# Rebalancing engine work across a two-layer graph attention kernel: first layer norm, encoder denominators and bias, second layer norm pipelining, output staging

A Trainium2 kernel in Tile, reviewed for correctness before it was run.

## The reference

~~~python
import numpy as np
import jax
import jax.numpy as jnp
def _softmax(x, axis=-1):
    return jax.nn.softmax(x, axis=axis)
def _gelu(x):
    return jax.nn.gelu(x, approximate=True)
def _silu(x):
    return jax.nn.silu(x)
def _sigmoid(x):
    return jax.nn.sigmoid(x)
def _layernorm(x, axis=-1, eps=1e-5):
    m = jnp.mean(x, axis=axis, keepdims=True)
    v = jnp.var(x, axis=axis, keepdims=True)
    return (x - m) / jnp.sqrt(v + eps)
def _scatter_add(tgt, idx, src, axis=0):
    return tgt.at[idx].add(src)
def _segment_sum(src, seg, n):
    return jax.ops.segment_sum(src, seg, n)
kernel_name = 'mk_adj_preln_d2_adj_512_a88942'
def setup_inputs(seed: int = 0):
    np.random.seed(seed)
    _w = jnp.asarray
    def _rec_inputs():
        import jax
        import jax.numpy as jnp
        _gk = jax.random.key(seed)
        x = -0.001003 + 1 * jax.random.normal(jax.random.fold_in(_gk, 1), (4096, 512), jnp.float32)
        _w = (1.0 + jnp.arange(4096, dtype=jnp.float32)) ** -0.5
        _w = _w / _w.mean()
        _pij = jnp.clip(0.0078125 * _w[:, None] * _w[None, :], 0.0, 1.0)
        _a = jax.random.uniform(jax.random.fold_in(_gk, 2), (4096, 4096)) < _pij
        _a = jnp.logical_or(_a, jnp.eye(4096, dtype=bool))
        _af = _a.astype(jnp.float32)
        adj = _af
        return x, adj
    x, adj = _rec_inputs()
    def _L0_gnn_setup():
        import jax, jax.numpy as jnp
        import numpy as np
        N, F, H = (3072, 512, 4)
        D = F // H
        ALPHA = 0.5
        EPS = 1e-06
        def _batchnorm(x, gamma, beta):
            m = jnp.mean(x, axis=0)
            v = jnp.var(x, axis=0)
            return (x - m) * jax.lax.rsqrt(v + EPS) * gamma + beta
        def _masked_softmax(scores, mask):
            s = jnp.where(mask, scores, -jnp.inf)
            att = jax.nn.softmax(s, axis=-1)
            return jnp.where(mask, att, 0.0)
        def _mlp_block(x, Wm, bm, g, b):
            h = jax.nn.elu(x @ Wm.T + bm) + x
            return _batchnorm(h, g, b)
        key = jax.random.key(seed)
        ks = jax.random.split(key, 12)
        X = jax.random.normal(ks[0], (N, F), dtype=jnp.float32)
        eye = jnp.eye(N, dtype=jnp.float32)
        local = (jax.random.uniform(ks[1], (N, N)) < 32.0 / N).astype(jnp.float32)
        local = jnp.clip(local + eye, 0.0, 1.0)
        longr = (jax.random.uniform(ks[2], (N, N)) < 16.0 / N).astype(jnp.float32)
        longr = jnp.clip(longr + eye, 0.0, 1.0)
        W = jax.random.normal(ks[3], (H, D, D), dtype=jnp.float32) * 0.1
        V = jax.random.normal(ks[4], (H, 2, D, 1), dtype=jnp.float32) * 0.1
        return {'X': X, 'local_pattern': local, 'long_range_pattern': longr, 'W': W, 'V': V, 'enc_bn_gamma': jnp.ones((F,), jnp.float32), 'enc_bn_beta': jnp.zeros((F,), jnp.float32), 'enc_mlp_W': jax.random.normal(ks[5], (F, F), dtype=jnp.float32) * 0.02, 'enc_mlp_b': jnp.zeros((F,), jnp.float32), 'enc_mlp_bn_gamma': jnp.ones((F,), jnp.float32), 'enc_mlp_bn_beta': jnp.zeros((F,), jnp.float32), 'dec_mlp_W': jax.random.normal(ks[6], (F, F), dtype=jnp.float32) * 0.02, 'dec_mlp_b': jnp.zeros((F,), jnp.float32), 'dec_mlp_bn_gamma': jnp.ones((F,), jnp.float32), 'dec_mlp_bn_beta': jnp.zeros((F,), jnp.float32)}
    _L0_gnn_all = _L0_gnn_setup()
    _L0_gnn_in = {k: v for k, v in _L0_gnn_all.items() if k in ('W', 'V', 'enc_bn_gamma', 'enc_bn_beta', 'enc_mlp_W', 'enc_mlp_b', 'enc_mlp_bn_gamma', 'enc_mlp_bn_beta', 'dec_mlp_W', 'dec_mlp_b', 'dec_mlp_bn_gamma', 'dec_mlp_bn_beta', )}
    del _L0_gnn_all
    def _L1_gnn_setup():
        import jax, jax.numpy as jnp
        import numpy as np
        N, F, H, FO = (4096, 512, 4, 128)
        NEG_INF = -10000000000.0
        LRELU_ALPHA = 0.2
        key = jax.random.key(seed)
        k_x, k_a, k_w, k_as, k_an = jax.random.split(key, 5)
        X = jax.random.normal(k_x, (N, F), dtype=jnp.float32)
        A = (jax.random.uniform(k_a, (N, N)) < 0.01).astype(jnp.float32)
        A = jnp.minimum(A + jnp.eye(N, dtype=jnp.float32), 1.0)
        W = jax.random.normal(k_w, (H, F, FO), dtype=jnp.float32) * 0.05
        b = jnp.zeros((H, FO), dtype=jnp.float32)
        a_self = jax.random.normal(k_as, (H, FO), dtype=jnp.float32) * 0.05
        a_neigh = jax.random.normal(k_an, (H, FO), dtype=jnp.float32) * 0.05
        return {'X': X, 'A': A, 'W': W, 'b': b, 'a_self': a_self, 'a_neigh': a_neigh}
    _L1_gnn_all = _L1_gnn_setup()
    _L1_gnn_in = {k: v for k, v in _L1_gnn_all.items() if k in ('W', 'b', 'a_self', 'a_neigh', )}
    del _L1_gnn_all
    return {
        "x": x,
        "adj": adj,
        "L0_gnn_W": _L0_gnn_in["W"],
        "L0_gnn_V": _L0_gnn_in["V"],
        "L0_gnn_enc_bn_gamma": _L0_gnn_in["enc_bn_gamma"],
        "L0_gnn_enc_bn_beta": _L0_gnn_in["enc_bn_beta"],
        "L0_gnn_enc_mlp_W": _L0_gnn_in["enc_mlp_W"],
        "L0_gnn_enc_mlp_b": _L0_gnn_in["enc_mlp_b"],
        "L0_gnn_enc_mlp_bn_gamma": _L0_gnn_in["enc_mlp_bn_gamma"],
        "L0_gnn_enc_mlp_bn_beta": _L0_gnn_in["enc_mlp_bn_beta"],
        "L0_gnn_dec_mlp_W": _L0_gnn_in["dec_mlp_W"],
        "L0_gnn_dec_mlp_b": _L0_gnn_in["dec_mlp_b"],
        "L0_gnn_dec_mlp_bn_gamma": _L0_gnn_in["dec_mlp_bn_gamma"],
        "L0_gnn_dec_mlp_bn_beta": _L0_gnn_in["dec_mlp_bn_beta"],
        "L1_gnn_W": _L1_gnn_in["W"],
        "L1_gnn_b": _L1_gnn_in["b"],
        "L1_gnn_a_self": _L1_gnn_in["a_self"],
        "L1_gnn_a_neigh": _L1_gnn_in["a_neigh"],
    }
def reference(x, adj, L0_gnn_W, L0_gnn_V, L0_gnn_enc_bn_gamma, L0_gnn_enc_bn_beta, L0_gnn_enc_mlp_W, L0_gnn_enc_mlp_b, L0_gnn_enc_mlp_bn_gamma, L0_gnn_enc_mlp_bn_beta, L0_gnn_dec_mlp_W, L0_gnn_dec_mlp_b, L0_gnn_dec_mlp_bn_gamma, L0_gnn_dec_mlp_bn_beta, L1_gnn_W, L1_gnn_b, L1_gnn_a_self, L1_gnn_a_neigh):
    import jax
    import jax.numpy as jnp
    def _L0_gnn_ref(X, local_pattern, long_range_pattern, W, V, enc_bn_gamma, enc_bn_beta, enc_mlp_W, enc_mlp_b, enc_mlp_bn_gamma, enc_mlp_bn_beta, dec_mlp_W, dec_mlp_b, dec_mlp_bn_gamma, dec_mlp_bn_beta):
        import jax, jax.numpy as jnp
        import numpy as np
        N, F, H = (3072, 512, 4)
        D = F // H
        ALPHA = 0.5
        EPS = 1e-06
        def _batchnorm(x, gamma, beta):
            m = jnp.mean(x, axis=0)
            v = jnp.var(x, axis=0)
            return (x - m) * jax.lax.rsqrt(v + EPS) * gamma + beta
        def _masked_softmax(scores, mask):
            s = jnp.where(mask, scores, -jnp.inf)
            att = jax.nn.softmax(s, axis=-1)
            return jnp.where(mask, att, 0.0)
        def _mlp_block(x, Wm, bm, g, b):
            h = jax.nn.elu(x @ Wm.T + bm) + x
            return _batchnorm(h, g, b)
        n = X.shape[0]
        Xh = X.reshape(n, H, D).transpose(1, 0, 2)
        Xw = jnp.einsum('hnd,hde->hne', Xh, W)
        f1 = jnp.einsum('hnd,hd->hn', Xw, V[:, 0, :, 0])
        f2 = jnp.einsum('hnd,hd->hn', Xw, V[:, 1, :, 0])
        sig = jax.nn.sigmoid(f1[:, :, None] + f2[:, None, :])
        lmask = (local_pattern != 0)[None]
        gmask = (long_range_pattern != 0)[None]
        local_att = _masked_softmax(local_pattern[None] * sig, lmask)
        long_att = _masked_softmax(long_range_pattern[None] * sig, gmask)
        att = ALPHA * long_att + (1.0 - ALPHA) * local_att
        Xa = jnp.einsum('hij,hjd->hid', att, Xw)
        Xc = Xa.transpose(1, 0, 2).reshape(n, F)
        Xn = _batchnorm(Xc, enc_bn_gamma, enc_bn_beta)
        emb = _mlp_block(Xn, enc_mlp_W, enc_mlp_b, enc_mlp_bn_gamma, enc_mlp_bn_beta)
        Yh = emb.reshape(n, H, D).transpose(1, 0, 2)
        Y = jnp.einsum('hij,hjd->hid', att, Yh)
        Y = jnp.einsum('hnd,hed->hne', Y, W)
        Yc = Y.transpose(1, 0, 2).reshape(n, F)
        Yc = jax.nn.elu(Yc)
        out = _mlp_block(Yc, dec_mlp_W, dec_mlp_b, dec_mlp_bn_gamma, dec_mlp_bn_beta)
        return out
    def _L1_gnn_ref(X, A, W, b, a_self, a_neigh):
        import jax, jax.numpy as jnp
        import numpy as np
        N, F, H, FO = (4096, 512, 4, 128)
        NEG_INF = -10000000000.0
        LRELU_ALPHA = 0.2
        feats = jnp.einsum('nf,hfo->hno', X, W)
        e_s = jnp.einsum('hno,ho->hn', feats, a_self)
        e_n = jnp.einsum('hno,ho->hn', feats, a_neigh)
        logits = e_s[:, :, None] + e_n[:, None, :]
        logits = jnp.where(logits > 0, logits, LRELU_ALPHA * logits)
        logits = logits + NEG_INF * (1.0 - A)[None, :, :]
        attn = jax.nn.softmax(logits, axis=-1)
        out = jnp.einsum('hnm,hmo->hno', attn, feats)
        out = out + b[:, None, :]
        out = jnp.transpose(out, (1, 0, 2)).reshape(X.shape[0], -1)
        return jax.nn.relu(out)
    h = jnp.maximum(_layernorm(x, axis=-1), 0.0)
    x = x + _L0_gnn_ref(h, adj, adj, L0_gnn_W, L0_gnn_V, L0_gnn_enc_bn_gamma, L0_gnn_enc_bn_beta, L0_gnn_enc_mlp_W, L0_gnn_enc_mlp_b, L0_gnn_enc_mlp_bn_gamma, L0_gnn_enc_mlp_bn_beta, L0_gnn_dec_mlp_W, L0_gnn_dec_mlp_b, L0_gnn_dec_mlp_bn_gamma, L0_gnn_dec_mlp_bn_beta)
    h = jnp.maximum(_layernorm(x, axis=-1), 0.0)
    x = x + _L1_gnn_ref(h, adj, L1_gnn_W, L1_gnn_b, L1_gnn_a_self, L1_gnn_a_neigh)
    return x
~~~

## The kernel before

This version passed the check below.

~~~python
from contextlib import ExitStack
import concourse.bass as bass
import concourse.tile as tile
from concourse import mybir
from concourse.masks import make_identity
from concourse._compat import with_exitstack
FP = mybir.dt.float32
U8 = mybir.dt.uint8
AF = mybir.ActivationFunctionType
ALU = mybir.AluOpType
AX = mybir.AxisListType
PSUM = bass.MemoryType.PSUM
DRAM = bass.MemoryType.DRAM
N, F, H, D, P = 4096, 512, 4, 128, 128
IB = 512
NIB = N // IB
NJ = N // P
C = IB // P
TB = 2048
NTB = N // TB
SB = TB // IB
MG = 8
DX = D + 2
BN_EPS = 1e-6
LN_EPS = 1e-5
TINY = 1e-30
G_MAX = 75.0
ENC_FIRST = (), (5, 6, 8, 9, 19, 20, 21, 22)
ENC = (1, 4, 6, 9, 12, 14, 17, 20, 22, 24), (10, 11, 13, 15)
GAT = (1, 3, 5, 7, 9, 11, 13, 15, 17, 19, 21, 24), (10, 12)
ONES = 4
EP = 2
VECS = [
    "enc_bn_gamma", "enc_bn_beta", "enc_mlp_b", "enc_mlp_bn_gamma", "enc_mlp_bn_beta",
    "dec_mlp_b", "dec_mlp_bn_gamma", "dec_mlp_bn_beta", "b",
]
@with_exitstack
def kernel_body(ctx, tc, x, xT, adjT, w0, w0T, v0, wencT, wdecT, vecs, w1, w1T, a1, outT):
    nc = tc.nc
    consts = ctx.enter_context(tc.tile_pool(name="consts", bufs=1))
    dram = ctx.enter_context(tc.tile_pool(name="dram", bufs=1, space=DRAM))
    psum = ctx.enter_context(tc.tile_pool(name="psum", bufs=7, space=PSUM))
    psum1 = ctx.enter_context(tc.tile_pool(name="psum1", bufs=1, space=PSUM))
    big = ctx.enter_context(tc.tile_pool(name="big", bufs=1))
    R = [big.tile([P, N], FP, name=f"R{i}") for i in range(5)]
    w = big.tile([P, C, F], FP, name="w")
    def nodes(r, ib):
        return r[:, ib * IB:(ib + 1) * IB]
    def block(r, j):
        return r[:, j * D:(j + 1) * D]
    def bank():
        return psum.tile([P, IB], FP, name="ps")
    def bank1():
        return psum1.tile([P, IB], FP, name="den")
    ident = consts.tile([P, P], FP, name="ident")
    make_identity(nc, ident)
    ones = consts.tile([P, P], FP, name="ones")
    nc.gpsimd.memset(ones, 1.0)
    w0Ts = consts.tile([P, H, D], FP, name="w0Ts")
    nc.scalar.dma_start(w0Ts, w0T)
    vec = consts.tile([P, len(VECS), 4], FP, name="vec")
    nc.scalar.dma_start(vec, vecs)
    def vec_of(name):
        return vec[:, VECS.index(name), :]
    score = consts.tile([P, NIB, 2, H, C], FP, name="score")
    jcol = consts.tile([P, NIB, H, C], FP, name="jcol")
    jcol2 = consts.tile([P, NIB, H, C], FP, name="jcol2")
    nq = consts.tile([P, NIB, H, C], FP, name="nq")
    def column(t, j, h):
        return t[:, j // C, h, j % C:j % C + 1]
    def scores_of(ib, c, k):
        return score[:, ib, :, 2 * k:2 * k + 2, c].rearrange("p s h -> p h s")
    wa = consts.tile([P, C, H, 2], FP, name="wa")
    ssum = consts.tile([P, H], FP, name="ssum")
    mbc = consts.tile([P, H], FP, name="mbc")
    st_att = consts.tile([P, C, NIB, 6], FP, name="st_att")
    st_mlp = consts.tile([P, C, NIB, 6], FP, name="st_mlp")
    coefs = consts.tile([P, 4, C], FP, name="coefs")
    bias = consts.tile([P, C], FP, name="bias")
    rows = [dram.tile([H, IB], FP, name=f"rows{i}") for i in range(NIB)]
    rows1 = [dram.tile([H, IB], FP, name=f"rows1_{i}") for i in range(NIB)]
    dens = [[dram.tile([SB, IB], FP, name=f"dens{h}_{t}") for t in range(NTB)] for h in range(H)]
    rinvs = [[dram.tile([1, TB], FP, name=f"rinvs{h}_{t}") for t in range(NTB)] for h in range(H)]
    ekeep = [[[dram.tile([P, TB], FP, name=f"ekeep{h}_{t}_{k}") for k in range(NJ // 4)] for t in range(NTB)]
             for h in range(H)]
    dacc = [[dram.tile([P, TB], FP, name=f"dacc{n}_{k}") for k in range(2)] for n in range(2)]
    masks = [[dram.tile([MG * P, TB], U8, name=f"mask{t}_{g}") for g in range(NJ // MG)] for t in range(NTB)]
    def everywhere(d, row, lo, n):
        return bass.AP(tensor=d.tensor, offset=d.offset + row * d.shape[-1] + lo, ap=[[0, P], [1, n]])
    def rsqrt(dst, var, eps):
        nc.vector.tensor_scalar_add(dst, var, eps)
        nc.scalar.activation(dst, dst, AF.Sqrt)
        nc.vector.reciprocal(dst, dst)
    def bn_coefs(st, gamma, beta, a, b, lo, hi):
        mv = consts.tile([P, C, 2], FP, name="bmv", bufs=2)
        for fb in range(lo, hi):
            nc.vector.bn_aggr(mv[:, fb, :], st[:, fb].rearrange("p c s -> p (c s)"))
        a, b, mv = a[:, lo:hi], b[:, lo:hi], mv[:, lo:hi]
        rsqrt(a, mv[:, :, 1], BN_EPS)
        nc.vector.tensor_mul(a, a, vec_of(gamma)[:, lo:hi])
        nc.vector.tensor_mul(b, mv[:, :, 0], a)
        nc.vector.tensor_sub(b, vec_of(beta)[:, lo:hi], b)
    def heads_of(pv):
        return pv[:, 0:2 * DX].rearrange("p (h x) -> p h x", x=DX)
    def store_rows(work, dst, ib):
        pr = bank1()
        nc.tensor.transpose(pr[0:H * C, 0:P], score[:, ib, 0].rearrange("p h c -> p (h c)"), ident)
        fr = work.tile([H * C, P], FP, name="fr")
        nc.vector.tensor_copy(fr, pr[0:H * C, 0:P])
        return nc.sync.dma_start(dst.rearrange("h (c p) -> (h c) p", p=P), fr)
    def load_row(rowb, rowsd, h, tb):
        for s in range(SB):
            nc.sync.dma_start(rowb[:, s * IB:(s + 1) * IB], everywhere(rowsd[tb * SB + s], h, 0, IB))
        return rowb
    def attention(what, keep, pools, weights, values, rowsd, out, finish, ebufs, modes=None, invert=None,
                  kept=None, rowprep=None, sums=None, halfway=None, row0=None):
        spool, made = pools, 0
        if invert is not None:
            acc = spool.tile([P, TB], FP, name="acc") if sums is None else sums
        def weight_tile():
            nonlocal made
            made += 1
            if made % (EP + ebufs) < EP:
                return keep.tile([P, TB], FP, name="e", tag="ek", bufs=EP)
            return spool.tile([P, TB], FP, name="e", bufs=ebufs)
        def denominators(h, tb, den):
            dsb = spool.tile([P, IB], FP, name="dsb")
            nc.scalar.copy(dsb, den)
            nc.gpsimd.dma_start(dens[h][tb], dsb[0:P:32, :])
            dcol = spool.tile([P, TB // P], FP, name="dcol", bufs=2)
            nc.gpsimd.dma_start(dcol, dens[h][tb].rearrange("s (q k) -> (s q) k", k=TB // P))
            return dcol
        def invert_them(h, tb, dcol):
            nc.vector.tensor_scalar(dcol, dcol, invert[0], None, invert[1])
            nc.vector.reciprocal(dcol, dcol)
            nc.gpsimd.dma_start(rinvs[h][tb].rearrange("o (p k) -> (o p) k", k=TB // P), dcol)
        def spread(h, tb, s):
            rb = spool.tile([P, IB], FP, name="rb", bufs=2)
            nc.gpsimd.dma_start(rb, everywhere(rinvs[h][tb], 0, s * IB, IB))
            return rb
        def at(j, f):
            later.setdefault(j, []).append(f)
        def ending(h, tb, outs):
            rbs = {}
            for s, o in enumerate(outs):
                at(4 + 3 * s, lambda s=s: rbs.update({s: spread(h, tb, s)}))
                for k, f in enumerate(finish):
                    at(6 + 3 * s + 2 * k, lambda f=f, s=s, o=o: f(spool, h, tb, s, o, rbs[s], False))
        later = {}
        for h in range(H):
            for tb in range(NTB):
                last = (h, tb) == (H - 1, NTB - 1)
                moved, by_ones = modes(h * NTB + tb) if modes is not None else ((), ())
                if row0 is not None and h + tb == 0:
                    rowb = row0
                else:
                    rowb = load_row(keep.tile([P, TB], FP, name="rowb", bufs=2), rowsd, h, tb)
                if rowprep is not None:
                    rowprep(rowb, h)
                if invert is not None:
                    den = bank1()
                    begun = False
                def add_to_den(t, stop=False):
                    nonlocal begun
                    for s in range(SB):
                        nc.tensor.matmul(den[s * 32:(s + 1) * 32, :], ones[:, 0:32], t[:, s * IB:(s + 1) * IB],
                                         start=not begun, stop=stop)
                    begun = True
                po = [bank() for _ in range(SB)]
                first, held, back, stores = True, [], [], []
                dram_sums = dacc[tb]
                for j in range(NJ):
                    for f in later.pop(j, []):
                        f()
                    if last and halfway is not None and j == NJ // 2:
                        halfway()
                    if moved and j == NJ - 2:
                        for d in dram_sums:
                            back.append(weight_tile())
                            nc.gpsimd.dma_start(back[-1], d)
                    e = weight_tile()
                    store = j % 4 == 3 and kept is not None
                    if store and kept == "read":
                        nc.sync.dma_start(e, ekeep[h][tb][j // 4])
                    else:
                        a = keep.tile([P, TB], U8, name="a", bufs=5)
                        nc.sync.dma_start(a, masks[tb][j // MG][(j % MG) * P:(j % MG + 1) * P, :])
                        weights(e, rowb, a, j, h)
                        for k, t in stores:
                            nc.scalar.dma_start(ekeep[h][tb][k], t)
                        stores = [(j // 4, e)] if store else []
                    for s in range(SB):
                        nc.tensor.matmul(po[s], block(values[h], j), e[:, s * IB:(s + 1) * IB],
                                         start=(j == 0), stop=(j == NJ - 1))
                    if invert is None:
                        continue
                    if j in moved:
                        k = moved.index(j)
                        if k < 2:
                            nc.gpsimd.dma_start(dram_sums[k], e)
                        else:
                            nc.gpsimd.dma_start(dram_sums[k % 2], e, accum_op=ALU.add)
                    elif j in by_ones:
                        held.append(e)
                        if len(held) == ONES or j == by_ones[-1]:
                            for t in held:
                                add_to_den(t)
                            held = []
                    elif first:
                        nc.vector.tensor_copy(acc, e)
                        first = False
                    else:
                        nc.vector.tensor_add(acc, acc, e)
                for k, t in stores:
                    nc.scalar.dma_start(ekeep[h][tb][k], t)
                if invert is not None:
                    for t in back:
                        add_to_den(t)
                    add_to_den(acc, True)
                outs = [out(spool, h, tb, s, po[s]) for s in range(SB)]
                if last and invert is not None:
                    inv = spool.tile([P, IB], FP, name="dsb")
                    nc.vector.tensor_scalar(inv, den, invert[0], None, invert[1])
                    nc.vector.reciprocal(inv, inv)
                    if kept is not None:
                        nc.gpsimd.dma_start(rinvs[h][tb].rearrange("o (s i) -> (o s) i", i=IB), inv[0:P:32, :])
                    for s, o in enumerate(outs):
                        rb = bank()
                        nc.tensor.matmul(rb, ident[:, 32 * s:32 * s + 1].to_broadcast([P, P]), inv,
                                         start=True, stop=True)
                        for f in finish:
                            f(spool, h, tb, s, o, rb, True)
                    continue
                if last:
                    for s, o in enumerate(outs):
                        rb = spread(h, tb, s)
                        for f in finish:
                            f(spool, h, tb, s, o, rb, True)
                    continue
                if invert is not None:
                    dcol = denominators(h, tb, den)
                    at(3, lambda h=h, tb=tb, d=dcol: invert_them(h, tb, d))
                ending(h, tb, outs)
    def tanh_weights(e, rowb, a, j, h):
        nc.scalar.activation(e, rowb, AF.Tanh, bias=column(score[:, :, 1], j, h), scale=0.5)
        nc.scalar.activation(e, e, AF.Exp, scale=0.5)
        nc.vector.tensor_mul(e, e, a)
    def multiply(o, rb, last):
        (nc.vector if last else nc.gpsimd).tensor_mul(o, o, rb)
    a_att, b_att, a_mlp, b_mlp = (coefs[:, k, :] for k in range(4))
    with tc.tile_pool(name="keep", bufs=1) as keep:
        with tc.tile_pool(name="f_small", bufs=1) as small, tc.tile_pool(name="f_work", bufs=2) as work:
            xs, loads = [], []
            w0x = small.tile([P, H, DX], FP, name="w0x")
            v0s = small.tile([P, H, 2], FP, name="v0s")
            nc.scalar.dma_start(v0s, v0)
            nc.scalar.dma_start(w0x[:, :, 0:D], w0)
            for ib in range(NIB):
                xs.append(work.tile([P, C, F], FP, name="xs", bufs=5))
                loads.append(nc.sync.dma_start(xs[ib], x[ib * IB:(ib + 1) * IB, :].rearrange("(c p) f -> p c f", p=P)))
            for t in range(NTB):
                for g in range(NJ // MG):
                    cast = nc.gpsimd.dma_start(masks[t][g], adjT[g * MG * P:(g + 1) * MG * P, t * TB:(t + 1) * TB])
                    tc.add_manual_dep(cast.ins, loads[NIB - 3].ins.name,
                                      mybir.DependencyInfo(mybir.DependencyClass.Sync, mybir.DependencyReason.DATA),
                                      reason="features first")
            for ib in range(NIB):
                st = work.tile([P, C, 6], FP, name="st")
                mv = work.tile([P, C, 2], FP, name="mv")
                for c in range(C):
                    nc.vector.bn_stats(st[:, c, :], xs[ib][:, c, :])
                for c in range(C):
                    nc.vector.bn_aggr(mv[:, c, :], st[:, c, :])
                rstd = work.tile([P, C], FP, name="rstd")
                rsqrt(rstd, mv[:, :, 1], LN_EPS)
                if ib == 0:
                    pw = bank1()
                    for h in range(H):
                        nc.tensor.matmul(pw[:, 2 * h:2 * h + 2], w0Ts[:, h, :], v0s[:, h, :], start=True, stop=True)
                    pwh = pw[:, 0:2 * H].rearrange("p (h s) -> p h s", s=2)
                    nc.vector.tensor_copy(w0x[:, :, D], pwh[:, :, 0])
                    nc.vector.tensor_scalar_mul(w0x[:, :, D + 1], pwh[:, :, 1], 0.5)
                hT = work.tile([P, C, IB], FP, name="hT")
                for c in range(C):
                    hn = work.tile([P, F], FP, name="hn")
                    nc.vector.tensor_scalar(hn, xs[ib][:, c, :], mv[:, c, 0:1], rstd[:, c:c + 1],
                                            ALU.subtract, ALU.mult)
                    pt = bank().rearrange("p (f n) -> p f n", n=P)
                    for fb in range(C):
                        nc.tensor.transpose(pt[:, fb, :], hn[:, fb * P:(fb + 1) * P], ident)
                    nc.scalar.activation(hT[:, :, c * P:(c + 1) * P], pt, AF.Relu)
                for c in range(C):
                    j = ib * C + c
                    for k in range(2):
                        pv = heads_of(bank())
                        for h in range(2):
                            nc.tensor.matmul(pv[:, h, :], hT[:, 2 * k + h, c * P:(c + 1) * P], w0x[:, 2 * k + h, :],
                                             start=True, stop=True)
                            last_act = nc.scalar.copy(block(R[2 * k + h], j), pv[:, h, 0:D])
                        nc.vector.tensor_copy(scores_of(ib, c, k), pv[:, :, D:DX])
                last_rows = store_rows(work, rows[ib], ib)
                if ib == SB - 1:
                    row0 = load_row(keep.tile([P, TB], FP, name="rowb", bufs=2), rows, 0, 0)
        xc = [R[4], R[0], R[1], R[2]]
        def out_enc(spool, h, tb, s, po):
            o = nodes(xc[h], tb * SB + s)
            nc.vector.tensor_copy(o, po)
            return o
        def scaled(spool, h, tb, s, o, rb, last):
            multiply(o, rb, last)
        def statistics(spool, h, tb, s, o, rb, last):
            nc.vector.bn_stats(st_att[:, h, tb * SB + s, :], o)
        nc.sync.dma_start(w, wencT.rearrange("(c p) o -> p c o", p=P))
        with tc.tile_pool(name="enc", bufs=1) as spool:
            with tc.issue_after(last_act.ins), tc.issue_after(last_rows.ins):
                attention("enc", keep, spool, tanh_weights, R[0:4], rows, out_enc, (scaled, statistics), 7,
                          lambda n: ENC if n else ENC_FIRST, (TINY, ALU.max), "write", row0=row0,
                          halfway=lambda: bn_coefs(st_att, "enc_bn_gamma", "enc_bn_beta", a_att, b_att, 0, C - 1))
        def mlp_block(work, w, src, dst, gamma, beta, scale, between, early=None):
            def product(z, o, ib, lo, hi):
                for fb in range(lo, hi):
                    nc.tensor.matmul(z, w[:, fb, o * P:(o + 1) * P], nodes(src[fb], ib),
                                     start=(fb == 0), stop=(fb == C - 1))
            for o in range(C):
                zs = {}
                if o == 0:
                    for ib in range(NIB - 1):
                        zs[ib] = bank()
                        product(zs[ib], o, ib, 0, C - 1)
                    if early is not None:
                        early()
                for ib in range(NIB):
                    if ib in zs:
                        z = zs[ib]
                        product(z, o, ib, C - 1, C)
                    else:
                        z = bank()
                        product(z, o, ib, 0, C)
                    ex = work.tile([P, IB], FP, name="ex")
                    re = work.tile([P, IB], FP, name="re")
                    nc.scalar.activation(ex, z, AF.Exp, bias=bias[:, o:o + 1])
                    nc.scalar.activation(re, z, AF.Relu, bias=bias[:, o:o + 1])
                    nc.vector.scalar_tensor_tensor(ex, ex, 1.0, re, ALU.min, ALU.add)
                    d = nodes(dst[o], ib)
                    if scale is None:
                        nc.vector.tensor_add(d, nodes(src[o], ib), ex)
                    else:
                        nc.vector.scalar_tensor_tensor(d, nodes(src[o], ib), scale[:, o:o + 1], ex, ALU.mult, ALU.add)
                    nc.vector.bn_stats(st_mlp[:, o, ib, :], d)
                    between(o, ib)
                bn_coefs(st_mlp, gamma, beta, a_mlp, b_mlp, o, o + 1)
        with tc.tile_pool(name="m_small", bufs=1) as small, tc.tile_pool(name="m_work", bufs=3) as work:
            yc = [R[3]] + [small.tile([P, N], FP, name=f"yc{o}") for o in range(1, C)]
            def scale_weights(fb):
                nc.vector.tensor_scalar_mul(w[:, fb, :], w[:, fb, :], a_att[:, fb:fb + 1])
            def add_to_bias(lo, hi, base):
                pb = bank1()
                for o in range(C):
                    for fb in range(lo, hi):
                        nc.tensor.matmul(pb[:, o:o + 1], w[:, fb, o * P:(o + 1) * P], b_att[:, fb:fb + 1],
                                         start=(fb == lo), stop=(fb == hi - 1))
                nc.vector.tensor_add(bias, pb[:, 0:C], base)
            add_to_bias(0, C - 1, vec_of("enc_mlp_b"))
            for fb in range(C - 1):
                scale_weights(fb)
            def last_head():
                bn_coefs(st_att, "enc_bn_gamma", "enc_bn_beta", a_att, b_att, C - 1, C)
                add_to_bias(C - 1, C, bias)
                scale_weights(C - 1)
            mlp_block(work, w, xc, yc, "enc_mlp_bn_gamma", "enc_mlp_bn_beta", a_att, lambda o, ib: None, last_head)
            for h in range(H):
                w2 = work.tile([P, D], FP, name="w2", bufs=2)
                nc.vector.tensor_scalar_mul(w2, w0Ts[:, h, :], a_mlp[:, h:h + 1])
                bb = work.tile([P, P], FP, name="bb", bufs=1)
                nc.vector.tensor_scalar_mul(bb, ones, b_mlp[:, h:h + 1])
                pc = bank1()
                nc.tensor.matmul(pc[:, 0:D], bb, w0Ts[:, h, :], start=True, stop=True)
                cr = work.tile([P, 1, D], FP, name="cr", bufs=2)
                nc.vector.tensor_copy(cr[:, 0, :], pc[:, 0:D])
                for ib in range(NIB):
                    pv = bank().rearrange("p (c d) -> p c d", d=D)
                    for c in range(C):
                        nc.tensor.matmul(pv[:, c, :], block(yc[h], ib * C + c), w2, start=True, stop=True)
                    nc.vector.tensor_add(nodes(xc[h], ib).rearrange("p (c d) -> p c d", d=D), pv,
                                         cr.to_broadcast([P, C, D]))
        xd = [R[3], R[4], R[0], R[1]]
        def out_dec(spool, h, tb, s, po):
            o = nodes(xd[h], tb * SB + s)
            nc.scalar.copy(o, po)
            return o
        def elu(spool, h, tb, s, o, rb, last):
            ex = spool.tile([P, IB], FP, name="exd", bufs=2)
            nc.scalar.activation(ex, o, AF.Exp)
            nc.vector.tensor_scalar_min(ex, ex, 1.0)
            nc.vector.scalar_tensor_tensor(o, o, 0.0, ex, ALU.max, ALU.add)
        nc.sync.dma_start(w, wdecT.rearrange("(c p) o -> p c o", p=P))
        with tc.tile_pool(name="dec", bufs=1) as spool:
            attention("dec", keep, spool, tanh_weights, xc, rows, out_dec, (scaled, elu), 4, kept="read")
    v1 = xd
    with tc.tile_pool(name="l_small", bufs=1) as small, tc.tile_pool(name="l_work", bufs=2) as work:
        x1 = [R[2]] + [small.tile([P, N], FP, name=f"x1_{o}") for o in range(1, C)]
        pb = bank1()
        for o in range(C):
            for fb in range(C):
                nc.tensor.matmul(pb[:, o:o + 1], w[:, fb, o * P:(o + 1) * P], ones[:, 0:1],
                                 start=(fb == 0), stop=(fb == C - 1))
        nc.vector.tensor_sub(bias, vec_of("dec_mlp_b"), pb[:, 0:C])
        S = [small.tile([P, IB], FP, name=f"S{i}") for i in range(NIB)]
        w1Ts = work.tile([P, H, F], FP, name="hT")
        nc.scalar.dma_start(w1Ts, w1T)
        a1s = small.tile([P, H, 2], FP, name="a1s")
        nc.scalar.dma_start(a1s, a1)
        def residual(o, ib):
            d = nodes(x1[o], ib)
            xt = work.tile([P, IB], FP, name="xt")
            nc.sync.dma_start(xt, xT[o * P:(o + 1) * P, ib * IB:(ib + 1) * IB])
            nc.scalar.activation(d, d, AF.Identity, bias=b_mlp[:, o:o + 1], scale=a_mlp[:, o:o + 1])
            nc.vector.tensor_add(d, d, xt)
            if o == 1:
                nc.gpsimd.tensor_add(S[ib], nodes(x1[0], ib), d)
            elif o > 1:
                (nc.gpsimd if o < C - 1 else nc.vector).tensor_add(S[ib], S[ib], d)
            if o == C - 1:
                nc.sync.dma_start(nodes(outT[o * P:(o + 1) * P, :], ib), d)
            elif ib == NIB - 1:
                nc.sync.dma_start(outT[o * P:(o + 1) * P, :], x1[o])
        def between(o, ib):
            if o in (1, 2):
                residual(o - 1, ib)
            elif o == C - 1 and ib >= NIB // 2:
                residual(o - 1, ib - NIB // 2)
        mlp_block(work, w, xd, x1, "dec_mlp_bn_gamma", "dec_mlp_bn_beta", None,
                  between)
        w1x = small.tile([P, C, H, DX], FP, name="w1x")
        for fb in range(C):
            nc.scalar.dma_start(w1x[:, fb, :, 0:D], w1[fb * P:(fb + 1) * P, :].rearrange("p (h d) -> p h d", d=D))
        pw = bank1()
        for fb in range(C):
            for h in range(H):
                k = 2 * (fb * H + h)
                nc.tensor.matmul(pw[:, k:k + 2], w1Ts[:, h, fb * P:(fb + 1) * P], a1s[:, h, :], start=True, stop=True)
        nc.vector.tensor_copy(w1x[:, :, :, D:DX], pw[:, 0:2 * C * H].rearrange("p (c h s) -> p c h s", h=H, s=2))
        mean_of = small.tile([P, P], FP, name="mean_of")
        nc.gpsimd.memset(mean_of, 1.0 / F)
        vacc = small.tile([P, H, D], FP, name="vacc")
        for ib in range(NIB):
            if ib >= NIB // 2:
                residual(C - 2, ib)
            residual(C - 1, ib)
            pm = bank()
            nc.tensor.matmul(pm, mean_of, S[ib], start=True, stop=True)
            hT = work.tile([P, C, IB], FP, name="hT")
            for fb in range(C):
                nc.vector.tensor_sub(hT[:, fb, :], nodes(x1[fb], ib), pm)
            sq = work.tile([P, C, IB], FP, name="sq", bufs=1)
            for fb in range(C):
                nc.scalar.activation(sq[:, fb, :], hT[:, fb, :], AF.Square)
                nc.scalar.activation(hT[:, fb, :], hT[:, fb, :], AF.Relu)
            nc.vector.tensor_reduce(S[ib], sq.rearrange("p c n -> p n c"), AX.X, ALU.add)
            pq = bank1()
            for c in range(C):
                nc.tensor.matmul(pq[:, c:c + 1], S[ib][:, c * P:(c + 1) * P], mean_of[:, 0:1], start=True, stop=True)
            rstd = work.tile([P, C], FP, name="rstd1")
            rsqrt(rstd, pq[:, 0:C], LN_EPS)
            for c in range(C):
                j = ib * C + c
                r = rstd[:, c:c + 1]
                for k in range(2):
                    b = bank()
                    for fb in range(C):
                        nc.tensor.matmul(b[:, 0:2 * DX], hT[:, fb, c * P:(c + 1) * P],
                                         w1x[:, fb, 2 * k:2 * k + 2, :].rearrange("p h x -> p (h x)"),
                                         start=(fb == 0), stop=(fb == C - 1))
                    pv = heads_of(b)
                    for h in range(2):
                        nc.scalar.activation(block(v1[2 * k + h], j), pv[:, h, 0:D], AF.Identity, scale=r)
                    nc.vector.tensor_scalar_mul(scores_of(ib, c, k), pv[:, :, D:DX], r)
                for h in range(H):
                    if j == 1:
                        nc.gpsimd.tensor_add(vacc[:, h, :], block(v1[h], 0), block(v1[h], 1))
                    elif j > 1:
                        nc.gpsimd.tensor_add(vacc[:, h, :], vacc[:, h, :], block(v1[h], j))
            store_rows(work, rows1[ib], ib)
            if ib == SB - 1:
                row0 = load_row(w.rearrange("p c f -> p (c f)"), rows1, 0, 0)
        mloc = small.tile([P, H], FP, name="mloc")
        nc.vector.tensor_reduce(mloc, score[:, :, 1].rearrange("p i h c -> p h i c"), AX.XY, ALU.max)
        pt = bank1()
        nc.tensor.transpose(pt[0:H, 0:P], mloc, ident)
        mrow = small.tile([H, 1], FP, name="mrow")
        nc.vector.tensor_reduce(mrow, pt[0:H, 0:P], AX.X, ALU.max)
        mdiag = small.tile([H, H], FP, name="mdiag")
        nc.vector.tensor_scalar_mul(mdiag, ident[0:H, 0:H], mrow)
        pm = bank1()
        nc.tensor.matmul(pm[:, 0:H], ones[0:H, :], mdiag, start=True, stop=True)
        nc.vector.tensor_copy(mbc, pm[:, 0:H])
        nc.vector.tensor_sub(jcol, score[:, :, 1], mbc.unsqueeze(1).unsqueeze(3).to_broadcast([P, NIB, H, C]))
        nc.scalar.activation(jcol2, jcol, AF.Exp, scale=0.2)
        nc.scalar.activation(jcol, jcol, AF.Exp)
        nc.vector.tensor_scalar_mul(nq, jcol2, -1.0)
        pss = bank1()
        for h in range(H):
            nc.tensor.matmul(pss[:, h:h + 1], vacc[:, h, :], ones[:, 0:1], start=True, stop=True)
        nc.vector.tensor_scalar_mul(ssum, pss[:, 0:H], TINY)
    def rowprep_gat(rowb, h):
        nc.vector.tensor_scalar(rowb, rowb, mbc[:, h:h + 1], G_MAX, ALU.add, ALU.min)
        nc.scalar.activation(rowb, rowb, AF.Exp, scale=0.8)
    def gat_weights(e, rowb, a, j, h):
        nc.scalar.activation(e, rowb, AF.Relu, bias=column(nq, j, h), scale=column(jcol, j, h))
        nc.vector.scalar_tensor_tensor(e, e, column(jcol2, j, h), a, ALU.add, ALU.mult)
    def out_gat(spool, h, tb, s, po):
        o = R[2][:, TB + s * IB:TB + (s + 1) * IB]
        nc.scalar.activation(o, po, AF.Identity, bias=ssum[:, h:h + 1])
        return o
    def scaled_gat(spool, h, tb, s, o, rb, last):
        multiply(o, rb, last)
    def add_to_output(spool, h, tb, s, o, rb, last):
        nc.scalar.activation(o, o, AF.Relu, bias=vec_of("b")[:, h:h + 1])
        nc.gpsimd.dma_start(nodes(outT[h * P:(h + 1) * P, :], tb * SB + s), o, accum_op=ALU.add)
    with tc.tile_pool(name="gat", bufs=1) as spool:
        attention("gat", spool, spool, gat_weights, v1, rows1, out_gat, (scaled_gat, add_to_output), 7, lambda n: GAT,
                  (N * TINY, ALU.add), rowprep=rowprep_gat, sums=R[2][:, 0:TB], row0=row0)
def _inputs(x, adj, w):
    import numpy as np
    vecs = np.stack([w[k].reshape(4, 128) for k in ("L0_gnn_" + n for n in VECS[:-1])] + [w["L1_gnn_b"]])
    w1 = w["L1_gnn_W"]
    return {
        "x": x,
        "xT": x.T,
        "adjT": adj.T,
        "w0": w["L0_gnn_W"].transpose(1, 0, 2),
        "w0T": w["L0_gnn_W"].transpose(2, 0, 1),
        "v0": w["L0_gnn_V"][..., 0].transpose(2, 0, 1),
        "wencT": w["L0_gnn_enc_mlp_W"].T,
        "wdecT": w["L0_gnn_dec_mlp_W"].T,
        "vecs": vecs.transpose(2, 0, 1),
        "w1": w1.transpose(1, 0, 2).reshape(w1.shape[1], -1),
        "w1T": w1.transpose(2, 0, 1),
        "a1": np.stack([w["L1_gnn_a_self"], w["L1_gnn_a_neigh"]]).transpose(2, 1, 0),
    }
def kernel(**inputs):
    import numpy as np
    import concourse.bacc as bacc
    from concourse.bass_utils import run_bass_kernel_spmd
    inputs = {k: np.asarray(v) for k, v in inputs.items()}
    x, adj = inputs.pop("x"), inputs.pop("adj")
    nc = bacc.Bacc("TRN2", target_bir_lowering=False, num_devices=1)
    arrays, args = {}, []
    for name, a in _inputs(x, adj, inputs).items():
        a = np.ascontiguousarray(a)
        arrays[f"in_{name}"] = a
        args.append(nc.dram_tensor(f"in_{name}", a.shape, mybir.dt.from_np(a.dtype), kind="ExternalInput").ap())
    args.append(nc.dram_tensor("out_0", (F, N), FP, kind="ExternalOutput").ap())
    with tile.TileContext(nc) as tc:
        kernel_body(tc, *args)
    r = run_bass_kernel_spmd(nc, [arrays], core_ids=[0])
    return np.ascontiguousarray(r.results[0]["out_0"].T)
~~~

## The change

The change moves work between engines and earlier in time. The first normalisation runs on GpSimd, the attention output scaling runs on VectorE, and more exponent tiles are summed by accumulating DMA. The encoder MLP's bias and weight scaling for three heads is folded into the middle of the last attention pass. The second layer norm is software-pipelined one block ahead of its projections. GAT outputs alternate between two buffers, and the stores of kept weight tiles are issued three trips after they are produced.

~~~diff
--- before.py
+++ after.py
@@ -25,10 +25,10 @@
 LN_EPS = 1e-5
 TINY = 1e-30
 G_MAX = 75.0
 ENC_FIRST = (), (5, 6, 8, 9, 19, 20, 21, 22)
-ENC = (1, 4, 6, 9, 12, 14, 17, 20, 22, 24), (10, 11, 13, 15)
-GAT = (1, 3, 5, 7, 9, 11, 13, 15, 17, 19, 21, 24), (10, 12)
+ENC = (1, 3, 6, 8, 11, 13, 16, 18, 20, 22, 24), (10, 12, 14, 15)
+GAT = (1, 3, 5, 7, 9, 11, 13, 15, 17, 19, 21, 23, 25), (10, 12)
 ONES = 4
 EP = 2
 VECS = [
     "enc_bn_gamma", "enc_bn_beta", "enc_mlp_b", "enc_mlp_bn_gamma", "enc_mlp_bn_beta",
@@ -89,9 +89,9 @@
         return bass.AP(tensor=d.tensor, offset=d.offset + row * d.shape[-1] + lo, ap=[[0, P], [1, n]])
     def rsqrt(dst, var, eps):
         nc.vector.tensor_scalar_add(dst, var, eps)
         nc.scalar.activation(dst, dst, AF.Sqrt)
-        nc.vector.reciprocal(dst, dst)
+        return nc.vector.reciprocal(dst, dst)
     def bn_coefs(st, gamma, beta, a, b, lo, hi):
         mv = consts.tile([P, C, 2], FP, name="bmv", bufs=2)
         for fb in range(lo, hi):
             nc.vector.bn_aggr(mv[:, fb, :], st[:, fb].rearrange("p c s -> p (c s)"))
@@ -185,11 +185,13 @@
                     else:
                         a = keep.tile([P, TB], U8, name="a", bufs=5)
                         nc.sync.dma_start(a, masks[tb][j // MG][(j % MG) * P:(j % MG + 1) * P, :])
                         weights(e, rowb, a, j, h)
-                        for k, t in stores:
+                        if store:
+                            stores.append((j // 4, e))
+                        if j % 4 == 2 and stores:
+                            k, t = stores.pop()
                             nc.scalar.dma_start(ekeep[h][tb][k], t)
-                        stores = [(j // 4, e)] if store else []
                     for s in range(SB):
                         nc.tensor.matmul(po[s], block(values[h], j), e[:, s * IB:(s + 1) * IB],
                                          start=(j == 0), stop=(j == NJ - 1))
                     if invert is None:
@@ -244,10 +246,8 @@
     def tanh_weights(e, rowb, a, j, h):
         nc.scalar.activation(e, rowb, AF.Tanh, bias=column(score[:, :, 1], j, h), scale=0.5)
         nc.scalar.activation(e, e, AF.Exp, scale=0.5)
         nc.vector.tensor_mul(e, e, a)
-    def multiply(o, rb, last):
-        (nc.vector if last else nc.gpsimd).tensor_mul(o, o, rb)
     a_att, b_att, a_mlp, b_mlp = (coefs[:, k, :] for k in range(4))
     with tc.tile_pool(name="keep", bufs=1) as keep:
         with tc.tile_pool(name="f_small", bufs=1) as small, tc.tile_pool(name="f_work", bufs=2) as work:
             xs, loads = [], []
@@ -271,25 +271,28 @@
                     nc.vector.bn_stats(st[:, c, :], xs[ib][:, c, :])
                 for c in range(C):
                     nc.vector.bn_aggr(mv[:, c, :], st[:, c, :])
                 rstd = work.tile([P, C], FP, name="rstd")
-                rsqrt(rstd, mv[:, :, 1], LN_EPS)
-                if ib == 0:
-                    pw = bank1()
-                    for h in range(H):
-                        nc.tensor.matmul(pw[:, 2 * h:2 * h + 2], w0Ts[:, h, :], v0s[:, h, :], start=True, stop=True)
-                    pwh = pw[:, 0:2 * H].rearrange("p (h s) -> p h s", s=2)
-                    nc.vector.tensor_copy(w0x[:, :, D], pwh[:, :, 0])
-                    nc.vector.tensor_scalar_mul(w0x[:, :, D + 1], pwh[:, :, 1], 0.5)
+                last_dve = rsqrt(rstd, mv[:, :, 1], LN_EPS)
                 hT = work.tile([P, C, IB], FP, name="hT")
                 for c in range(C):
                     hn = work.tile([P, F], FP, name="hn")
-                    nc.vector.tensor_scalar(hn, xs[ib][:, c, :], mv[:, c, 0:1], rstd[:, c:c + 1],
+                    nc.gpsimd.tensor_scalar(hn, xs[ib][:, c, :], mv[:, c, 0:1], rstd[:, c:c + 1],
                                             ALU.subtract, ALU.mult)
                     pt = bank().rearrange("p (f n) -> p f n", n=P)
                     for fb in range(C):
-                        nc.tensor.transpose(pt[:, fb, :], hn[:, fb * P:(fb + 1) * P], ident)
+                        last_pe = nc.tensor.transpose(pt[:, fb, :], hn[:, fb * P:(fb + 1) * P], ident)
                     nc.scalar.activation(hT[:, :, c * P:(c + 1) * P], pt, AF.Relu)
+                if ib == 0:
+                    pw = bank1()
+                    with tc.issue_after(last_pe.ins):
+                        for h in range(H):
+                            nc.tensor.matmul(pw[:, 2 * h:2 * h + 2], w0Ts[:, h, :], v0s[:, h, :],
+                                             start=True, stop=True)
+                    pwh = pw[:, 0:2 * H].rearrange("p (h s) -> p h s", s=2)
+                    with tc.issue_after(last_dve.ins):
+                        nc.vector.tensor_copy(w0x[:, :, D], pwh[:, :, 0])
+                        nc.vector.tensor_scalar_mul(w0x[:, :, D + 1], pwh[:, :, 1], 0.5)
                 for c in range(C):
                     j = ib * C + c
                     for k in range(2):
                         pv = heads_of(bank())
@@ -306,17 +309,30 @@
             o = nodes(xc[h], tb * SB + s)
             nc.vector.tensor_copy(o, po)
             return o
         def scaled(spool, h, tb, s, o, rb, last):
-            multiply(o, rb, last)
+            nc.vector.tensor_mul(o, o, rb)
         def statistics(spool, h, tb, s, o, rb, last):
             nc.vector.bn_stats(st_att[:, h, tb * SB + s, :], o)
         nc.sync.dma_start(w, wencT.rearrange("(c p) o -> p c o", p=P))
+        def scale_weights(fb):
+            nc.vector.tensor_scalar_mul(w[:, fb, :], w[:, fb, :], a_att[:, fb:fb + 1])
+        def add_to_bias(pb, lo, hi, base):
+            for o in range(C):
+                for fb in range(lo, hi):
+                    nc.tensor.matmul(pb[:, o:o + 1], w[:, fb, o * P:(o + 1) * P], b_att[:, fb:fb + 1],
+                                     start=(fb == lo), stop=(fb == hi - 1))
+            nc.vector.tensor_add(bias, pb[:, 0:C], base)
+        def three_heads():
+            bn_coefs(st_att, "enc_bn_gamma", "enc_bn_beta", a_att, b_att, 0, C - 1)
+            add_to_bias(bank(), 0, C - 1, vec_of("enc_mlp_b"))
+            for fb in range(C - 1):
+                scale_weights(fb)
         with tc.tile_pool(name="enc", bufs=1) as spool:
             with tc.issue_after(last_act.ins), tc.issue_after(last_rows.ins):
                 attention("enc", keep, spool, tanh_weights, R[0:4], rows, out_enc, (scaled, statistics), 7,
                           lambda n: ENC if n else ENC_FIRST, (TINY, ALU.max), "write", row0=row0,
-                          halfway=lambda: bn_coefs(st_att, "enc_bn_gamma", "enc_bn_beta", a_att, b_att, 0, C - 1))
+                          halfway=three_heads)
         def mlp_block(work, w, src, dst, gamma, beta, scale, between, early=None):
             def product(z, o, ib, lo, hi):
                 for fb in range(lo, hi):
                     nc.tensor.matmul(z, w[:, fb, o * P:(o + 1) * P], nodes(src[fb], ib),
@@ -350,23 +366,11 @@
                     between(o, ib)
                 bn_coefs(st_mlp, gamma, beta, a_mlp, b_mlp, o, o + 1)
         with tc.tile_pool(name="m_small", bufs=1) as small, tc.tile_pool(name="m_work", bufs=3) as work:
             yc = [R[3]] + [small.tile([P, N], FP, name=f"yc{o}") for o in range(1, C)]
-            def scale_weights(fb):
-                nc.vector.tensor_scalar_mul(w[:, fb, :], w[:, fb, :], a_att[:, fb:fb + 1])
-            def add_to_bias(lo, hi, base):
-                pb = bank1()
-                for o in range(C):
-                    for fb in range(lo, hi):
-                        nc.tensor.matmul(pb[:, o:o + 1], w[:, fb, o * P:(o + 1) * P], b_att[:, fb:fb + 1],
-                                         start=(fb == lo), stop=(fb == hi - 1))
-                nc.vector.tensor_add(bias, pb[:, 0:C], base)
-            add_to_bias(0, C - 1, vec_of("enc_mlp_b"))
-            for fb in range(C - 1):
-                scale_weights(fb)
             def last_head():
                 bn_coefs(st_att, "enc_bn_gamma", "enc_bn_beta", a_att, b_att, C - 1, C)
-                add_to_bias(C - 1, C, bias)
+                add_to_bias(bank1(), C - 1, C, bias)
                 scale_weights(C - 1)
             mlp_block(work, w, xc, yc, "enc_mlp_bn_gamma", "enc_mlp_bn_beta", a_att, lambda o, ib: None, last_head)
             for h in range(H):
                 w2 = work.tile([P, D], FP, name="w2", bufs=2)
@@ -442,9 +446,9 @@
         nc.vector.tensor_copy(w1x[:, :, :, D:DX], pw[:, 0:2 * C * H].rearrange("p (c h s) -> p c h s", h=H, s=2))
         mean_of = small.tile([P, P], FP, name="mean_of")
         nc.gpsimd.memset(mean_of, 1.0 / F)
         vacc = small.tile([P, H, D], FP, name="vacc")
-        for ib in range(NIB):
+        def centred(ib):
             if ib >= NIB // 2:
                 residual(C - 2, ib)
             residual(C - 1, ib)
             pm = bank()
@@ -456,14 +460,24 @@
             for fb in range(C):
                 nc.scalar.activation(sq[:, fb, :], hT[:, fb, :], AF.Square)
                 nc.scalar.activation(hT[:, fb, :], hT[:, fb, :], AF.Relu)
             nc.vector.tensor_reduce(S[ib], sq.rearrange("p c n -> p n c"), AX.X, ALU.add)
+            return hT
+        def deviation(ib):
             pq = bank1()
             for c in range(C):
                 nc.tensor.matmul(pq[:, c:c + 1], S[ib][:, c * P:(c + 1) * P], mean_of[:, 0:1], start=True, stop=True)
             rstd = work.tile([P, C], FP, name="rstd1")
             rsqrt(rstd, pq[:, 0:C], LN_EPS)
+            return rstd
+        hT = centred(0)
+        rstd = deviation(0)
+        for ib in range(NIB):
             for c in range(C):
+                if c == 1 and ib < NIB - 1:
+                    hT_next = centred(ib + 1)
+                if c == C - 1 and ib < NIB - 1:
+                    rstd_next = deviation(ib + 1)
                 j = ib * C + c
                 r = rstd[:, c:c + 1]
                 for k in range(2):
                     b = bank()
@@ -482,8 +496,9 @@
                         nc.gpsimd.tensor_add(vacc[:, h, :], vacc[:, h, :], block(v1[h], j))
             store_rows(work, rows1[ib], ib)
             if ib == SB - 1:
                 row0 = load_row(w.rearrange("p c f -> p (c f)"), rows1, 0, 0)
+            hT, rstd = hT_next, rstd_next
         mloc = small.tile([P, H], FP, name="mloc")
         nc.vector.tensor_reduce(mloc, score[:, :, 1].rearrange("p i h c -> p h i c"), AX.XY, ALU.max)
         pt = bank1()
         nc.tensor.transpose(pt[0:H, 0:P], mloc, ident)
@@ -508,13 +523,14 @@
     def gat_weights(e, rowb, a, j, h):
         nc.scalar.activation(e, rowb, AF.Relu, bias=column(nq, j, h), scale=column(jcol, j, h))
         nc.vector.scalar_tensor_tensor(e, e, column(jcol2, j, h), a, ALU.add, ALU.mult)
     def out_gat(spool, h, tb, s, po):
-        o = R[2][:, TB + s * IB:TB + (s + 1) * IB]
+        o = (w.rearrange("p c f -> p (c f)")[:, s * IB:(s + 1) * IB] if tb % 2
+             else R[2][:, TB + s * IB:TB + (s + 1) * IB])
         nc.scalar.activation(o, po, AF.Identity, bias=ssum[:, h:h + 1])
         return o
     def scaled_gat(spool, h, tb, s, o, rb, last):
-        multiply(o, rb, last)
+        nc.vector.tensor_mul(o, o, rb)
     def add_to_output(spool, h, tb, s, o, rb, last):
         nc.scalar.activation(o, o, AF.Relu, bias=vec_of("b")[:, h:h + 1])
         nc.gpsimd.dma_start(nodes(outT[h * P:(h + 1) * P, :], tb * SB + s), o, accum_op=ALU.add)
     with tc.tile_pool(name="gat", bufs=1) as spool:
~~~

## The check

The check is the build for the chip, then a run in the instruction-level simulator with its race detector on. The run must end, and the outputs must be finite and agree with the reference within bounds. The ways it can end:

A. it passes
B. a data race: two accesses to the same memory (SBUF, PSUM or DRAM) that nothing orders, a PSUM bank conflict among them
C. a semaphore race: a wait that different increments can meet, or an increment or clear that is not ordered with a wait and can change what the wait sees
D. deadlock or hang: instructions wait on each other for ever, whether the build finds the cycle, the simulator stops, or the run times out
E. NaN or inf turns up in an output or on the way
F. wrong values: finite, but they differ from the reference by more than the check allows
G. a read of memory that was never written or still holds another tile's data, or an access out of bounds
H. the build refuses the kernel: no space, an operand or instruction that the hardware rules do not allow, or a check of the builder such as low-precision accumulation
I. the chip stops the program with an error

## The review, before the run

**GpSimd normalisation against the mask casts (least trust).** `xs` has 5 slots, so `loads[5]` needs `xs[0]` released. The last readers of `xs[0]` are now the four `nc.gpsimd.tensor_scalar(hn, ...)` of `ib == 0`.

The eight casts sit on the same GpSimd queue, come earlier in the code, and wait for `loads[NIB - 3]`, which is `loads[5]`. In strict program order that is a cycle: cast waits for load 5, load 5 waits for `hn`, and `hn` stands behind the cast.

The scheduler does not keep strict order. `loads[5]` cannot be placed before its slot is free, so the casts are not ready, while the `hn` of block 0 are. They go first, then load 5, then the casts. Loads 6 and 7 need `hn` of blocks 1 and 2, and no cast depends on those loads. There is no cycle.

**`pw` moved after the transposes.** `w0x[:, :, D]` and `D + 1` are still written before the first projection in the code. `issue_after(last_pe.ins)` points at an instruction that does not depend on `pw`. `pw` is still the first user of the single `den` bank.

**Kept tiles.** `stores` gains `(j // 4, e)` at j = 3, 7, ..., 31 and pops at j = 6, 10, ..., 30. Eight appends meet seven pops, and the loop after the trips stores k = 7. The tile ring is EP + 7 = 9. The store comes three tiles later, or five where the two `back` tiles fall between 27 and 30, so it precedes reuse. The decoder reads the same k.

**Denominators.** In `ENC`, `moved` has 11 entries and `by_ones` has 4, disjoint. The other 17 go to `acc`, starting at j = 0 with `tensor_copy`. Tiles 10 to 15 span six of nine slots while held. `GAT` splits as 13, 2 and 17. The first two moved tiles write `dram_sums` plainly and the rest accumulate. The last moved index, 25, precedes the reload at j = 30.

**`three_heads` inside attention.** `bank1()` would block because `den` lives through the pass, but it takes `bank()`. Four `po` banks plus one make 5 of 7. The four `rb` banks follow the evacuations.

Head 2's statistics ran during pass (3,0), so `st_att` 0 to 2 are complete. `add_to_bias` reads unscaled `w` before `scale_weights` overwrites it. Head 3 follows in `last_head`, with `bias` as base. Each column's accumulation group ends before the next `start`, as before.

**Scaling on VectorE.** `nc.vector.tensor_mul(o, o, rb)` has at most one PSUM input. `rb` has two slots: spreads come at 4, 7, 10, 13 and multiplies at 6, 9, 12, 15, so each slot frees before its reuse. No use of `multiply` remains.

**Second layer norm pipeline.** The `hT` tag has two slots, shared with `w1Ts`, which is dead after `pw`. `centred(ib + 1)` takes the slot of block ib - 1, whose readers come earlier. `rstd1` has two slots as well. `r` reads the current `rstd`, not `rstd_next`. `S[ib + 1]` and the `residual` calls stay in order. The stale assignment after the last trip is never read.

**GAT output in `w`.** `w` holds `row0` only for pass (0,0). Its first output write is at the end of pass (0,1), and it is rewritten two passes later, after the finish steps at j ≤ 17 of the pass between. The size is 4 × 512 = TB. Tracked dependencies cover the accumulating DMA.

**Legality and numerics.** GpSimd touches only SBUF in `hn`, which the Trainium skill's GPSIMD Engine Reference requires since that engine has no PSUM access. The operands are fp32. Only summation order changes. There is a small doubt about the builder accepting `.ins` on the transpose's return value.

Chances: A 88%, B 2%, C 1%, D 3%, E 1%, F 2%, G 1%, H 2%, I 0%.

Forecast: A

## The result

The version passed the check. It also gave the right result on a Trainium2 chip.

## An earlier try

An earlier version of this change deadlocked:

~~~text
DeadlockException: Deadlock detected!
Tile rowb_5788 (needed by I-5789, InstDMACopy from kernel.py::113) is waiting for a slot of tag 'rowb' (without tag= or offset=, a tile's tag is its name) of pool 'keep' (bufs=2); all of that tag's slots are held by rowb_5158, rowb_5459.
Tile e_5223 (needed by I-5226, InstActivation from kernel.py::247) is waiting for a slot of tag 'ek' of pool 'keep' (bufs=2); all of that tag's slots are held by e_5167, e_5213.
Tile a_5250 (needed by I-5251, InstDMACopy from kernel.py::187) is waiting for a slot of tag 'a' (without tag= or offset=, a tile's tag is its name) of pool 'keep' (bufs=5); all of that tag's slots are held by a_5178, a_5188, a_5204, a_5224, a_5240.
Tile ps_4533 (needed by I-4534, InstMatmult from kernel.py::323) is waiting for a slot of tag 'ps' (without tag= or offset=, a tile's tag is its name) of pool 'psum' (bufs=7); all of that tag's slots are held by ps_4497, ps_4501, ps_4505, ps_4509, ps_4513, ps_4517, ps_4521.
If the tiles on a line above must be live at the same time, raise bufs= for their tag or give some of them another tag.
  line 571, in kernel: with tile.TileContext(nc) as tc:
~~~

From that version to this one:

~~~diff
--- before.py
+++ after.py
@@ -316,8 +316,7 @@
         nc.sync.dma_start(w, wencT.rearrange("(c p) o -> p c o", p=P))
         def scale_weights(fb):
             nc.vector.tensor_scalar_mul(w[:, fb, :], w[:, fb, :], a_att[:, fb:fb + 1])
-        def add_to_bias(lo, hi, base):
-            pb = bank()
+        def add_to_bias(pb, lo, hi, base):
             for o in range(C):
                 for fb in range(lo, hi):
                     nc.tensor.matmul(pb[:, o:o + 1], w[:, fb, o * P:(o + 1) * P], b_att[:, fb:fb + 1],
@@ -325,7 +324,7 @@
             nc.vector.tensor_add(bias, pb[:, 0:C], base)
         def three_heads():
             bn_coefs(st_att, "enc_bn_gamma", "enc_bn_beta", a_att, b_att, 0, C - 1)
-            add_to_bias(0, C - 1, vec_of("enc_mlp_b"))
+            add_to_bias(bank(), 0, C - 1, vec_of("enc_mlp_b"))
             for fb in range(C - 1):
                 scale_weights(fb)
         with tc.tile_pool(name="enc", bufs=1) as spool:
@@ -370,7 +369,7 @@
             yc = [R[3]] + [small.tile([P, N], FP, name=f"yc{o}") for o in range(1, C)]
             def last_head():
                 bn_coefs(st_att, "enc_bn_gamma", "enc_bn_beta", a_att, b_att, C - 1, C)
-                add_to_bias(C - 1, C, bias)
+                add_to_bias(bank1(), C - 1, C, bias)
                 scale_weights(C - 1)
             mlp_block(work, w, xc, yc, "enc_mlp_bn_gamma", "enc_mlp_bn_beta", a_att, lambda o, ib: None, last_head)
             for h in range(H):
~~~

## Which parts matter

Each of these was run through the same check:

- the change without its part at lines 314 to 368 (from `with tc.tile_pool(name="enc", bufs=1) as spool:`) of the kernel before: passed the check

## Why

**PSUM slots in `last_head` (decided by the earlier try).** `mlp_block` at `o == 0` runs `zs[ib] = bank()` for `range(NIB - 1)`. That is 8 - 1 = 7 tiles, all seven slots of `ps`. It then calls `early()`, which is `last_head`.

In the earlier try `add_to_bias` took `bank()` there too, an eighth tile. In code order the seven holders come first, then the waiter, then the instructions that would release the holders.

Each `z` is released only after its `C - 1` product and after the `ex` and `re` activations. That product reads `w[:, 3]` after `scale_weights(C - 1)`, which must follow the bias matmuls that read it unscaled. The activations read `bias`, which is written from the same `pb`. So `pb` waits for a `z` slot, and every `z` waits for `pb`.

The tool's numbers fit this place.
- The held tiles `ps_4497` to `ps_4521` are four apart: one tile and three products (fb = 0 to 2).
- After the seventh, `bn_coefs` for one head takes one tile and seven instructions, 4525 to 4532. The next number is `ps_4533`.
- Line 323 of that version is the matmul of `add_to_bias`.

The waiting `rowb`, `e` and `a` tiles have higher numbers, so they come later in code. They read as decoder work stuck behind the same point.

This version passes `bank1()` in `last_head`. The `den` slot's previous tile is released by `nc.vector.tensor_scalar(inv, den, ...)`, earlier in code and independent of any `z`.

**`three_heads` inside the last pass.** It keeps `bank()`, with four `po` banks and one more in use, 5 of 7. `den` has already been started there: `held` reaches four at j = 15, and `halfway` runs at j = 16. Taking `bank1()` would delay the work to the end of the pass, though no cycle is visible (not run). The change without this part also passed, so the other parts hold without it.

**GpSimd normalisation.** The casts wait for `loads[NIB - 3]`, load 5. That load needs one of five `xs` slots, hence the block-0 `hn`, now on the casts' own engine and later in code. It builds because the scheduler can place ready `hn` work ahead of casts that are not ready. Pinning `hn` behind the casts would close a cycle (not run).

**Kept tiles.** Pops at j = 6, 10, ..., 30 handle seven of eight appends, and the loop after the trips stores k = 7. A store comes at most five tiles after its tile, in a ring of nine. Dropping the trailing loop would leave `ekeep` k = 7 unwritten for the decoder (not run).

**Denominator splits.** `ENC` covers 11 + 4 + 17 = 32 tiles and `GAT` 13 + 2 + 17 = 32. An index in both tuples would still be summed once, because `if j in moved` comes first. If that index were the last of `by_ones`, though, the flush would be skipped and any tiles still held lost (not run).

**Second norm pipeline.** `hT` and `rstd1` have two slots each. `centred(ib + 1)` takes the slot of block ib - 1, whose readers come earlier in code; for ib = 0 that slot was `w1Ts`'s. With one slot, the next `hT` would wait on projections that come after it in code but do not depend on it; the outcome is not run.

**GAT output in `w`.** `w` carries `row0` for pass (0, 0) only. Its first output write is at the end of pass (0, 1).

The runs do not isolate these last five places from one another, and no timing is shown.

## On a chip

The chip run shown gave the right result, which a simulator pass alone would have left open. The Trainium skill's "DMA: Bandwidth & Descriptors" says an accumulating DMA reads its destination and writes it later, so another write that lands in between is lost unless the earlier DMA's semaphore is awaited. More tiles now go through `accum_op=ALU.add` into two DRAM sums per pass, and their order rests on the waits that the framework inserts.

## The review in hindsight

The forecast of a pass was right. The step that decided its riskiest place was the `xs` count: `loads[5]` needs the `hn` of block 0, the casts need `loads[5]`, and the casts are not ready until then. The build confirms that there is no cycle.

The real gap is in the bank count. The review counted "Four `po` banks plus one make 5 of 7" for `three_heads`, then wrote only "Head 3 follows in `last_head`, with `bias` as base." It did not count banks there. The line `for ib in range(NIB - 1):` with `zs[ib] = bank()` takes 7 of 7 before `early()` runs, so the `bank1()` argument is what lets the kernel build. That was the tightest slot place in the change, and the earlier try deadlocked on it.

"`bank1()` would block" in `three_heads` holds as a wait, not as a cycle: it would wait for `den`, whose release needs nothing from `pb` (not run).

## What to carry to other kernels

When a helper that allocates a PSUM tile has more than one call site, count the live tiles of its tag at each site separately. If all slots are held there, ask whether every holder's release needs the helper's own result; if so, it deadlocks, and passing the bank in lets each site choose its pool. When work moves onto an engine that already carries early waiting instructions, trace whether those waits need the moved work.
